# A change to a kernel

A Trainium2 kernel in raw Bass. Each change is traced through the code before it is run; then its result is given, and at the end why.

## The inputs

The reference program's inputs, by name, type and shape:

~~~text
L0_attn_x: float32 [2, 512, 256]
L0_attn_Wq: float32 [256, 256]
L0_attn_bq: float32 [256]
L0_attn_Wk: float32 [64, 256]
L0_attn_bk: float32 [64]
L0_attn_Wv: float32 [64, 256]
L0_attn_bv: float32 [64]
L0_attn_Wo: float32 [256, 256]
L0_attn_bo: float32 [256]
L0_ffn_w_gate: float32 [256, 8]
L0_ffn_w1: float32 [8, 256, 1024]
L0_ffn_w2: float32 [8, 1024, 256]
L0_c: float32 [2, 256]
L0_wmod: float32 [256, 1536]
~~~

## The kernel

This version passes the check below. Parts that the changes do not touch are left out, as marked.

~~~python
from contextlib import ExitStack
import concourse.bass as bass
from concourse import mybir
F32 = mybir.dt.float32
BF16 = mybir.dt.bfloat16
I32 = mybir.dt.int32
ALU = mybir.AluOpType
ACT = mybir.ActivationFunctionType
AX_X = mybir.AxisListType.X
P = 128
def adaln_attention_moe_kernel(nc, x, c_t, wmod, wkqv_t, bkq, bv, wo_t, bo, w_gate, w1, w2,
                               rope_cos, rope_sin, rope_rot, out):
    B = c_t.shape[1]
    S, D = x.shape
    T = S // B
    HD = 8
    HQ = D // HD
    HKV = bv.shape[0] // HD
    G = HQ // HKV
    NG = B * HKV
    E, _, F = w1.shape
    CAP = S // E
    DC = D // P
    NT = S // P
    TB = T // P
    FT = F // P
    CH = 6
# ... lines 28 to 33 stand in the diff
    SHIFT_ROW = 96
    BROWS = SHIFT_ROW + 2
    SLOTS = 4
    SCALE = float(HD) ** -0.5
# ... lines 38 to 45 stand in the diff
        def sem(name):
            return ctx.enter_context(nc.semaphore(name))
        bank = [ctx.enter_context(nc.psum_tensor(f"bank{i}", [P, 512], F32)) for i in range(8)]
        max_bank, exp_bank, o_bank, tr_bank = bank[0:4], bank[4:6], bank[6], bank[7]
# ... lines 50 to 52 left out
        PROJ_BANK = [4, 5, 3, 6, 4, 5]
        ROT_BANK = [7, 2, 0, 7, 7, 7]
        ROWS_BANK = [4, 5, 1, 7]
        X_BANK = [0, 1, 4, 5]
        CHUNK = DC * F
        wbuf = sb("experts", [P, 2 * E * CHUNK], F32)
        pbuf = sb("probs", [P, 2 * G * T], F32)
        qx = sb("qx", [P, SLOTS, G, T], BF16)
        kx = sb("kx", [P, SLOTS, T], BF16)
        xres = sb("x", [P, NT, D], F32)
        vx = sb("vx", [P, NG, TB * (HD + 1)], F32)
        vs = sb("vs", [P, SLOTS, TB, HD + 1], F32)
        attn = sb("attn", [P, B * DC, TB, P], F32)
        rows = sb("mod_rows", [P, 4, B, D], F32)
        osb = sb("o_sbuf", [P, T], F32)
        wo_sb = sb("wo", [P, DC, D], F32)
        wg_sb = sb("w_gate", [P, DC, E], F32)
# ... lines 70 to 72 left out
        ident = sb("ident", [P, P], F32)
        ident_h = sb("ident_h", [P, P], BF16)
        before = sb("before", [P, P], BF16)
        ones_h = sb("ones_h", [P, P], BF16)
# ... lines 77 to 88 left out
        rden = sb("rden", [P, TB, G], F32)
        expert_no = sb("expert_no", [P, NT, E], F32)
        g_work = sb("g_work", [P, 2, NT, E], F32)
        g_one = sb("g_one", [P, 8, NT], F32)
        onehot = sb("onehot", [P, NT, E], BF16)
# ... lines 94 to 100 stand in the diff
            at[0] += words
            assert at[0] <= 2 * E * CHUNK
            return wbuf[:, at[0] - words:at[0]]
        wmod_sb = early(DC * CH * D).rearrange("p (c n) -> p c n", c=DC)
# ... lines 105 to 112 left out
        b1_parts = [early(PARTS * T // 2).bitcast(BF16).rearrange("p (a t) -> p a t", a=PARTS)
                    for _ in range(3)]
        cos_sb, sin_sb = early(T), early(T)
        rot_sb = sb("rot", [P, P], F32)
        tile_words, tile_parts = b0_words + b1_words, b0_parts + b1_parts
# ... lines 118 to 134 stand in the diff
                 for e in range(E)]
        w1_v = w1.rearrange("e (c p) f -> e p c f", p=P)
        w2_v = w2.rearrange("e (t p) d -> e p t d", p=P)
        x_v = x.rearrange("(t p) d -> p t d", p=P)
        out_v = out.rearrange("(t p) d -> p t d", p=P)
# ... lines 140 to 150 left out
        c_in, wmod_in, wmod_rest_in, wkqv_in, bias_in, rope_in, wo_in = map(
# ... lines 152 to 155 left out
        routed_zero, zeros_done, o_clear, row_one = map(
            sem, ("routed_zero", "zeros_done", "o_clear", "row_one"))
# ... lines 158 to 164 left out
        rot_read, rot_copied, vx_done = map(sem, ("rot_read", "rot_copied", "vx_done"))
        split_by_dve, split_by_pool = sem("split_by_dve"), sem("split_by_pool")
        kx_written, qx_written = sem("kx_written"), sem("qx_written")
        kx_by_pool, qx_by_pool = sem("kx_by_pool"), sem("qx_by_pool")
        rows_in_dram, q0_written = sem("rows_in_dram"), sem("q0_written")
        q1_written = sem("q1_written")
        vo_bias_in = sem("vo_bias_in")
        rows_done, rows_copied = sem("rows_done"), sem("rows_copied")
        xg_done = sem("xg_done")
        dve_step, pool_step = sem("dve_step"), sem("pool_step")
        qk_in = [sem(f"qk_in{u}") for u in range(SLOTS)]
        shift_in = [sem(f"shift_in{u}") for u in range(SLOTS)]
        a_done, max_done, b_done, exp_done, pv_done = map(
            sem, ("a_done", "max_done", "b_done", "exp_done", "pv_done"))
        neg_hi, neg_done, negT_done, shift_saved = map(
# ... lines 180 to 199 stand in the diff
        def _(sp):
            sp.dma_start(cT[:], c_t.rearrange("(c p) b -> p c b", p=P)).then_inc(c_in, 16)
            sp.dma_start(xres[:, 0:TB, :], x_v[:, 0:TB, :]).then_inc(x_in[0], 16)
            wmod_v = wmod.rearrange("(c p) n -> p c n", p=P)
            sp.dma_start(wmod_sb[:, :, 0:2 * D], wmod_v[:, :, 0:2 * D]).then_inc(wmod_in, 16)
# ... lines 205 to 211 left out
            sp.dma_start(xres[:, TB:, :], x_v[:, TB:, :]).then_inc(x_in[1], 16)
            sp.dma_start(wmod_sb[:, :, 2 * D:], wmod_v[:, :, 2 * D:]).then_inc(wmod_rest_in, 16)
            sp.dma_start(bv_sb[:], bv.rearrange("(a n) -> a n", a=1).to_broadcast([P, HKV * HD])).then_inc(vo_bias_in, 16)
# ... lines 215 to 226 left out
            sp.dma_start(qx[0:ROWS, 0, :, :], qx_dram[0:G].rearrange("i r t -> r i t")).then_inc(qk_in[0], 16)
            sp.dma_start(q_rows(0, G, Q_ENDS[0]), q_parts(0, G, Q_ENDS[0])).then_inc(q1_written, 16)
            sp.wait_ge(split_by_dve, 2 * PARTS)
            sp.dma_start(q_rows(0, Q_ENDS[0], Q_ENDS[1]), q_parts(0, Q_ENDS[0], Q_ENDS[1])).then_inc(qx_written, 16)
            def load_group(g, u):
                sp.dma_start(kx[0:ROWS, u, :], kx_dram[g]).then_inc(qk_in[u], 16)
                sp.dma_start(qx[0:ROWS, u, :, :],
                             qx_dram[bass.ds(g * G, G)].rearrange("i r t -> r i t")).then_inc(qk_in[u], 16)
# ... lines 235 to 237 left out
            sp.wait_ge(q1_written, 16)
            load_group(1, 1)
            sp.wait_ge(qx_written, 16)
# ... lines 241 to 247 stand in the diff
                        sp.wait_ge(b_done, 16 * g)
                    load_group(g + 3, v)
# ... lines 250 to 255 stand in the diff
                else:
                    sp.dma_start(wbuf[:, bass.ds(g * CHUNK, CHUNK)].rearrange("p (t d) -> p t d", t=FT),
                                 w2_v[2 * it + v // 2]).then_inc(w_in[1], 16)
            period(-1, 3)
            with sp.Fori(0, TURNS) as it:
# ... lines 261 to 280 stand in the diff
            def link(ins):
                step[0] += 1
                ins.then_inc(pool_step, 1)
                pool.wait_ge(pool_step, step[0])
            link(nc.gpsimd.memset(ident[:], 0.0))
            nc.gpsimd.affine_select(out=ident[:], in_=ident[:], compare_op=ALU.not_equal, fill=1.0,
                                    base=0, pattern=[[-1, P]], channel_multiplier=1).then_inc(ident_done, 1)
# ... lines 288 to 291 left out
            for b in range(B):
                ts = slice(b * TB, (b + 1) * TB)
# ... lines 294 to 300 left out
            nc.gpsimd.affine_select(out=before[:], in_=ones_h[:], compare_op=ALU.is_gt, fill=0.0,
                                    base=0, pattern=[[1, P]], channel_multiplier=-1).then_inc(masks_done, 1)
            pool.wait_ge(masks_done, 1)
            nc.gpsimd.iota(expert_no[:], pattern=[[0, NT], [-1, E]], base=E, channel_multiplier=0,
                           allow_small_or_imprecise_dtypes=True).then_inc(masks_done, 1)
# ... lines 306 to 333 left out
            for m in (0, 3):
                gate = rows[:, m].rearrange("p b d -> p (b d)")
# ... lines 336 to 339 left out
                link(nc.gpsimd.tensor_tensor(gate, gate, sign, ALU.mult))
            for b in range(B):
                link(nc.gpsimd.tensor_tensor(ga_bo[:, b], rows[:, 0, b], bo_sb[:], ALU.mult))
                for t in range(b * TB, (b + 1) * TB):
                    nc.gpsimd.tensor_tensor(xres[:, t], xres[:, t], ga_bo[:, b], ALU.add).then_inc(xg_done, 1)
# ... lines 345 to 375 stand in the diff
            nc.scalar.activation(c_exp[:], cT[:], ACT.Exp, scale=-1.0).then_inc(c_exp_done, 1)
            def modulate(b):
                act.wait_ge(mod_saved, 2)
# ... lines 379 to 393 left out
            def copy_rows(k):
                b, half = k // 2, k % 2
# ... lines 396 to 418 left out
            def period(it, v):
                g = 4 * it + 1 + v
                for j in range(TB):
                    for i in range(G):
                        act.wait_ge(b_done, 16 * g + 4 * j + i + 1)
                        if i == 0 and not (v == 3 and isinstance(it, int) and j < 2):
                            act.wait_ge(pv_done, 4 * g + j - 1)
                        nc.scalar.activation(probs[:, j % 2, i, :], exp_bank[i % 2][:], ACT.Exp,
                                             scale=SCALE).then_inc(exp_done, 1)
                        if (j, i) == (0, 1) and not (v == 3 and isinstance(it, int)):
                            save_o(4 * g)
            def save_o(steps):
                act.wait_ge(pv_done, steps)
                nc.scalar.copy(osb[:], o_bank[:]).then_inc(o_saved, 1)
            period(-1, 3)
            with act.Fori(0, TURNS) as it:
                for v in range(SLOTS):
                    period(it, v)
# ... lines 437 to 454 stand in the diff
                    if e >= 2 and k == 0:
                        act.wait_ge(y_done, e - 1)
                    nc.scalar.activation(
                        gelu[:, e % 2, k * FT // 2:(k + 1) * FT // 2, :].rearrange("p f s -> p (f s)"),
                        bank[2 * (e % 2) + k][:], ACT.Gelu_apprx_tanh).then_inc(gelu_done, 1)
        @block.vector
        def _(dve):
            step = [0]
            def link(ins):
                step[0] += 1
                ins.then_inc(dve_step, 1)
                dve.wait_ge(dve_step, step[0])
# ... lines 467 to 475 left out
            def norm_stats(b, done, round):
                for t in range(b * TB, (b + 1) * TB):
                    nc.vector.bn_stats(stats[:, t, :], xres[:, t, :]).then_inc(stats_done, 1)
                dve.wait_ge(stats_done, TB * (B * round + b + 1))
                for t in range(b * TB, (b + 1) * TB):
                    ins = nc.vector.bn_aggr(meanvar[:, t, :], stats[:, t, :])
                link(ins)
                ts = slice(b * TB, (b + 1) * TB)
                nc.vector.tensor_scalar(rstd[:, ts], meanvar[:, ts, 1], EPS, None, ALU.add).then_inc(done, 1)
# ... lines 485 to 557 left out
            def norm(g, it, u):
                dve.wait_ge(oT_done, g + 1)
                o = tr_bank[:].rearrange("p (q i c) -> p q i c", q=TB, i=G)
                nc.vector.reciprocal(rden[:], o[:, :, :, HD]).then_inc(rden_done, 1)
                dve.wait_ge(rden_done, g + 1)
                nc.vector.tensor_tensor(
                    attn[:, it, :, u * G * HD:(u + 1) * G * HD].rearrange("p q (i d) -> p q i d", i=G),
                    o[:, :, :, 0:HD], rden[:].unsqueeze(3).to_broadcast([P, TB, G, HD]),
                    ALU.mult).then_inc(norm_done, 1)
            def period(it, v, second=True, third=True):
                g = 4 * it + 1 + v
                first = isinstance(it, int) and it == -1
                for j in range(TB):
                    ahead, jj, take = 1 + j // 2, (j + 2) % TB, (second, third)[j // 2]
                    if j == 2 and take:
                        dve.wait_ge(neg_done, g + 1)
                    for i in range(G):
                        if take:
                            take_max(16 * (g + ahead) + 4 * jj + i + 1, (v + 1 + ahead) % 2, 4 * i + jj, i)
                        if (j, i) == (1, 2) and not first:
                            norm(g - 1, it, v)
                        if (j, i) == (1, 3) and second:
                            split_max(g + 1, (v + 2) % 2)
                        if (j, i) == (2, 0) and second:
                            save_shift(g + 1, (v + 2) % 2, None if first else v, it + 1)
                        if (j, i) == (3, 2) and second:
                            copy_v(g + 1, (v + 2) % SLOTS)
# ... lines 585 to 596 left out
            period(-1, 3)
            with dve.Fori(0, TURNS) as it:
                for v in range(SLOTS):
# ... lines 600 to 621 stand in the diff
                link(nc.vector.tensor_tensor(h2[:, ts], h2[:, ts],
                                             rows[:, 2, b].unsqueeze(1).to_broadcast([P, TB, D]), ALU.mult))
                nc.vector.tensor_tensor(h2[:, ts], h2[:, ts],
# ... lines 625 to 673 stand in the diff
                for _ in range(times):
                    nc.tensor.matmul(bank[to][:, 0:blocks * P].rearrange("p (t q) -> p t q", t=blocks), ident[:],
                                     ident[:].unsqueeze(1).to_broadcast([P, blocks, P]), start=True, stop=True)
# ... lines 677 to 680 left out
            for m in range(2):
                for c in range(DC):
                    col = (m * DC + c) * B
                    for k in range(DC):
                        last = nc.tensor.matmul(bank[7][:, col:col + B],
# ... lines 686 to 688 left out
            def transpose_x(b):
                for c in range(DC):
                    for t in range(TB):
                        if c == 0:
                            pe.wait_ge(xn_done, TB * b + t + 1)
                        last = nc.tensor.transpose(bank[X_BANK[DC * b + c]][:, t * P:(t + 1) * P],
                                                   xn[:, TB * b + t, c * P:(c + 1) * P], ident[:])
                    last.then_inc(xT_done, 1)
            def project(n):
                b, r, lo = n // B_TILES, TILE_ROWS[n], n % B_TILES * P
                for c in range(DC):
                    last = nc.tensor.matmul(bank[PROJ_BANK[n]][0:r, :], wkqv_sb[:, c, lo:lo + r],
# ... lines 701 to 770 left out
            def exp_scores(slot, j, i, free):
                if free is not None:
                    pe.wait_ge(exp_done, free)
                nc.tensor.matmul(exp_bank[i % 2][:], kx[0:BROWS, slot, j * P:(j + 1) * P],
                                 qx[0:BROWS, slot, i, :], start=True, stop=True).then_inc(b_done, 1)
            def values(steps, slot, j):
                pe.wait_ge(exp_done, 4 * steps)
                for i in range(G):
                    last = nc.tensor.matmul(o_bank[32 * i:32 * i + HD + 1, :], vs[:, slot, j, :],
                                            probs[:, j % 2, i, :], start=(j == 0), stop=(j == TB - 1))
                last.then_inc(pv_done, 1)
            def transpose_max():
                nc.tensor.transpose(tr_bank[0:2 * G * TB, 0:P // 2].bitcast(BF16),
                                    negparts[:].rearrange("p a n -> p (a n)"), ident_h[:]).then_inc(negT_done, 1)
            def transpose_o():
# ... lines 786 to 792 stand in the diff
                if v == 3:
                    pe.wait_ge(rows_in_dram, it + 2)
                for j in range(TB):
# ... lines 796 to 798 left out
                    if j == 2 and take:
                        pe.wait_ge(qk_in[mslot], 32 * (it + (3 + v) // 4 + 1))
# ... lines 801 to 812 left out
                    if j == 1:
# ... lines 814 to 816 left out
                        else:
                            pe.wait_ge(o_saved, g)
                            if isinstance(it, int) and not second:
                                pe.wait_ge(norm_done, g - 1)
# ... lines 821 to 823 left out
                    if j == 2 and second:
                        pe.wait_ge(neg_done, g + 2)
                        if not first:
                            pe.wait_ge(norm_done, g)
                        transpose_max()
                    if j > 0:
                        values(4 * g + j, slot, j - 1)
                    elif not first:
                        values(4 * g, v % SLOTS, TB - 1)
# ... lines 833 to 838 stand in the diff
            pe.wait_ge(biased, 3)
            pe.wait_ge(rot_read, 2)
            pe.wait_ge(rot_copied, 1)
# ... lines 842 to 855 left out
            keep_clock(2, to=5)
            period(-1, 3)
            with pe.Fori(0, TURNS) as it:
# ... lines 859 to 925 stand in the diff
                        for c in range(DC):
                            last = nc.tensor.matmul(bank[2 * (e % 2) + k][:, f * P:(f + 1) * P],
                                                    w1_sb[e][:, c, f0:f0 + P],
                                                    routedT[:, c, e * CAP:(e + 1) * CAP],
                                                    start=(c == 0), stop=(c == DC - 1))
                    last.then_inc(h_done, 1)
            def expert_out(e):
                pe.wait_ge(gelu_done, 2 * e + 2)
                if e >= 2:
                    pe.wait_ge(y_saved, e - 1)
                for f in range(FT):
                    last = nc.tensor.matmul(bank[4 + e % 2][:, 0:D], gelu[:, e % 2, f, :], w2_sb[e][:, f, :],
                                            start=(f == 0), stop=(f == FT - 1))
                last.then_inc(y_done, 1)
            hidden(0)
            for e in range(E):
# ... lines 942 to 947 stand in the diff
    import concourse.bacc as bacc
    from concourse.bass_utils import run_bass_kernel_spmd
    a = {k: np.asarray(v) for k, v in dict(
# ... lines 951 to 953 left out
    B, T, D = a["x"].shape
    HD = 8
# ... lines 956 to 980 left out
~~~

## The check

Each version is built for the chip and then run in the instruction-level simulator with its race detector on. The run must end, and the outputs must be finite and agree with the reference within bounds. A version can fail by a data race, a semaphore race, a deadlock, NaN or inf, wrong values, a read of memory that it has not written, or a refusal by the build. The simulator fills memory that was never written with NaN and refuses most reads of bytes that still belong to an earlier tile. The race detector takes semaphore waits and drains, with what follows from them, as order. Queue order serves between TensorE's matmuls and transposes, except in the row-tile case below; on another engine it does not order a compute instruction's write after an earlier compute instruction's read, whatever the distance. It also counts as data races, when nothing orders them, two engines on one PSUM bank and 32-partition quadrant, reads included; two matmuls from different row tiles of one tiling mode into one bank and quadrant; and two Pool instructions in which different Q7 cores both read or both write the same 16 partitions, the cores being counted from each operand's start partition. A wait on an engine's compute instruction covers its earlier compute instructions. Most reads of SBUF or PSUM bytes last written under another tensor's name are refused, padding included.

## Change 1, to the kernel above

~~~diff
--- before.py
+++ after.py
@@ -28,6 +28,7 @@
     EPS = 1e-5
     GATE_MIN = 0.25
     FAR = 4 * S
+    TAGS = 4
     PARTS = 3
     COMBOS = PARTS * PARTS
     ROWS = COMBOS * HD
@@ -38,8 +39,8 @@
     assert (P, T, TB, G, DC, CAP, NG % SLOTS) == (128, 512, 4, 4, 2, P, 0)
     qx_dram = nc.dram_tensor("qx_scratch", (B * HQ, HD * COMBOS, T), BF16, kind="Internal").ap()
     kx_dram = nc.dram_tensor("kx_scratch", (NG, HD * COMBOS, T), BF16, kind="Internal").ap()
-    routed_dram = nc.dram_tensor("routed_scratch", (E * CAP, D), F32, kind="Internal").ap()
-    expert_dram = nc.dram_tensor("expert_scratch", (E * CAP, D), F32, kind="Internal").ap()
+    routed_dram = nc.dram_tensor("routed_scratch", (E * CAP, D + TAGS), F32, kind="Internal").ap()
+    x1_dram = nc.dram_tensor("x1_scratch", (S, D), F32, kind="Internal").ap()
     with ExitStack() as ctx:
         def sb(name, shape, dt):
             return ctx.enter_context(nc.sbuf_tensor("sb_" + name, shape, dt))
@@ -94,7 +95,8 @@
         gate_e, is_top = g_work[:, 0], g_work[:, 1]
         one = sb("one", [P, 1], F32)
         ga_bo = sb("ga_bo", [P, B, D], F32)
-        zeros_row = sb("zeros_row", [P, D], F32)
+        zeros_row = sb("zeros_row", [P, D + TAGS], F32)
+        token_of = sb("token_of", [P, E], I32)
         slot_i = sb("slot_i", [P, NT], I32)
         at = [6 * CHUNK]
         def early(words):
@@ -118,17 +120,21 @@
         xn = pbuf[:, 0:S * D // P].rearrange("p (t d) -> p t d", t=NT)
         hT = attn[:].rearrange("p a b c -> p (a b c)").rearrange("p (c s) -> p c s", c=DC)
         HALF = S * D // P
-        attnT = pbuf[:, 0:HALF].rearrange("p (a t) -> p a t", a=B * DC)
-        h2 = pbuf[:, HALF:2 * HALF].rearrange("p (t d) -> p t d", t=NT)
+        h2_at = 2 * (E - 1) * CHUNK + HALF // B
+        h2x = wbuf[:, h2_at:h2_at + NT * (D + TAGS)].rearrange("p (t d) -> p t d", t=NT)
+        h2 = h2x[:, :, 0:D]
+        attnT = [w.rearrange("p (c t) -> p c t", c=DC) for w in
+                 (wbuf[:, 2 * (E - 1) * CHUNK:h2_at], pbuf[:, 3 * HALF // 2:2 * HALF])]
         qx_words = qx[:].rearrange("p a b c -> p (a b c)").bitcast(F32)
-        h2T = qx_words[:, 0:HALF].rearrange("p (c s) -> p c s", c=DC)
-        routed = qx_words[:, HALF:2 * HALF].rearrange("p (e d) -> p e d", e=E)
+        h2T = qx_words[:, 0:HALF].rearrange("p (b c s) -> p b c s", b=B, c=DC)
+        gelu = qx_words[:, HALF:2 * HALF].rearrange("p (a f s) -> p a f s", a=2, f=FT)
+        gain, share = (kx[:].rearrange("p a b -> p (a b)").bitcast(F32)[:, k * D:(k + 1) * D] for k in range(2))
+        x1_slots = vx[:].rearrange("p g c -> p (g c)")[:, 0:2 * D].rearrange("p (a d) -> p a d", a=2)
+        y_slots = osb[:, :].rearrange("p (a d) -> p a d", a=2)
+        routed = pbuf[:, 0:E * (D + TAGS)].rearrange("p (e d) -> p e d", e=E)
         routedT = hT
-        gelu = pbuf[:, 0:HALF].rearrange("p (a f s) -> p a f s", a=2, f=FT)
-        picked = qx_words[:, 0:HALF].rearrange("p (t d) -> p t d", t=NT)
-        expert_sb = osb[:, :].rearrange("p (a d) -> p a d", a=2)
         probs = pbuf[:].rearrange("p (a i t) -> p a i t", a=2, i=G)
-        y_work = osb[:].rearrange("p (t d) -> p t d", t=2)
+        y_work = ga_bo[:]
         w1_sb = [wbuf[:, 2 * e * CHUNK:(2 * e + 1) * CHUNK].rearrange("p (c f) -> p c f", c=DC)
                  for e in range(E)]
         w2_sb = [wbuf[:, (2 * e + 1) * CHUNK:(2 * e + 2) * CHUNK].rearrange("p (t d) -> p t d", t=FT)
@@ -180,20 +186,24 @@
             sem, ("neg_hi", "neg_done", "negT_done", "shift_saved"))
         vs_done, o_saved, oT_done, rden_done, norm_done = map(
             sem, ("vs_done", "o_saved", "oT_done", "rden_done", "norm_done"))
-        h2_norm, rT_by_dve, rT_by_act = map(
-            sem, ("h2_norm", "rT_by_dve", "rT_by_act"))
+        h2_norm, rT_saved, gate_tagged = map(
+            sem, ("h2_norm", "rT_saved", "gate_tagged"))
         w_in = [sem(f"w_in{k}") for k in range(2)]
-        aT_done, aT_saved, wo_done, wo_read = map(sem, ("aT_done", "aT_saved", "wo_done", "wo_read"))
-        var2_done, rstd2_done, h2_done, h2T_done, h2T_saved = map(
-            sem, ("var2_done", "rstd2_done", "h2_done", "h2T_done", "h2T_saved"))
+        aT_done, aT_by_dve, aT_by_act, wo_done, wo_read = map(
+            sem, ("aT_done", "aT_by_dve", "aT_by_act", "wo_done", "wo_read"))
+        var2_done, rstd2_done, h2_done, h2T_done, h2T_by_dve, h2T_by_act = map(
+            sem, ("var2_done", "rstd2_done", "h2_done", "h2T_done", "h2T_by_dve", "h2T_by_act"))
         logits_done, gate_sub, gate_exp, onehot_done, count_done = map(
             sem, ("logits_done", "gate_sub", "gate_exp", "onehot_done", "count_done"))
         slots_done, scattered, rT_done = map(sem, ("slots_done", "scattered", "rT_done"))
-        routed_in = [sem(f"routed_in{k}") for k in range(2)]
+        routed_in = [sem(f"routed_in{k}") for k in range(E // 2)]
+        w7_in, tags_done = sem("w7_in"), sem("tags_done")
         h_done, gelu_done, y_done, y_saved = map(sem, ("h_done", "gelu_done", "y_done", "y_saved"))
+        x1_done, x1_written, x1_out = map(sem, ("x1_done", "x1_written", "x1_out"))
+        token_done, slots_clear, gain_done, y_scaled = map(
+            sem, ("token_done", "slots_clear", "gain_done", "y_scaled"))
+        x1_in = [sem(f"x1_in{k}") for k in range(2)]
         y_out = [sem(f"y_out{k}") for k in range(2)]
-        picked_zero, final_done, out_done = map(sem, ("picked_zero", "final_done", "out_done"))
-        picked_in = [sem(f"picked_in{t}") for t in range(NT)]
         block = ctx.enter_context(nc.Block())
         TURNS = (NG - 4) // SLOTS
         @block.sync
@@ -241,7 +251,7 @@
             load_group(2, 2)
             sp.wait_ge(shift_saved, 1)
             load_shift(0, 0)
-            def period(it, v, load=True, shift=True):
+            def period(it, v, load=True, shift=True, expert=True):
                 g = 4 * it + 1 + v
                 if load:
                     if not isinstance(it, int):
@@ -250,6 +260,8 @@
                 if shift:
                     sp.wait_ge(shift_saved, g + 2)
                     load_shift((v + 2) % 2, (v + 2) % SLOTS)
+                if not expert:
+                    return
                 if v % 2:
                     sp.dma_start(wbuf[:, bass.ds(g * CHUNK, CHUNK)].rearrange("p (c f) -> p c f", c=DC),
                                  w1_v[2 * it + (1 + v) // 2]).then_inc(w_in[0], 16)
@@ -261,20 +273,21 @@
                 for v in range(SLOTS):
                     period(it, v)
             period(TURNS, 0, load=False)
-            period(TURNS, 1, load=False)
-            period(TURNS, 2, load=False, shift=False)
+            period(TURNS, 1, load=False, expert=False)
+            x1_v = x1_dram.rearrange("(t p) d -> p t d", p=P)
+            for b in range(B):
+                ts = slice(b * TB, (b + 1) * TB)
+                sp.wait_ge(x1_done, TB // 2 * (b + 1))
+                sp.dma_start(x1_v[:, ts, :], xres[:, ts, :]).then_inc(x1_written, 16)
+                sp.dma_start(out_v[:, ts, :], xres[:, ts, :]).then_inc(x1_out, 16)
             sp.wait_ge(scattered, 16 * NT)
-            for half in range(2):
-                es = slice(half * E // 2, (half + 1) * E // 2)
+            for pair in range(E // 2):
+                es = slice(2 * pair, 2 * pair + 2)
                 sp.dma_start(routed[:, es, :],
-                             routed_dram.rearrange("(e p) d -> p e d", p=P)[:, es, :]).then_inc(routed_in[half], 16)
-            for e in range(E):
-                sp.wait_ge(y_saved, e + 1)
-                sp.dma_start(expert_dram[e * CAP:(e + 1) * CAP, :], expert_sb[:, e % 2, :]).then_inc(y_out[e % 2], 16)
-            for k in range(NT // 2):
-                sp.wait_ge(final_done, k + 1)
-                sp.dma_start(out_v[:, 2 * k:2 * k + 2, :], picked[:, 2 * k:2 * k + 2, :]).then_inc(out_done, 16)
-            sp.wait_ge(out_done, 16 * (NT // 2))
+                             routed_dram.rearrange("(e p) d -> p e d", p=P)[:, es, :]).then_inc(routed_in[pair], 16)
+            sp.dma_start(w1_sb[E - 1], w1_v[E - 1]).then_inc(w7_in, 16)
+            sp.dma_start(w2_sb[E - 1], w2_v[E - 1]).then_inc(w7_in, 16)
+            sp.wait_ge(x1_out, 16 * B)
         @block.gpsimd
         def _(pool):
             step = [0]
@@ -345,31 +358,50 @@
                     pool.wait_ge(xg_done, t + 1)
             nc.gpsimd.memset(zeros_row[:], 0.0).then_inc(zeros_done, 1)
             pool.wait_ge(zeros_done, 1)
+            link(nc.gpsimd.memset(h2x[:, :, D:], 0.0))
+            nc.gpsimd.iota(h2x[:, :, D:D + 1], pattern=[[-P, NT], [0, 1]], base=FAR, channel_multiplier=-1,
+                           allow_small_or_imprecise_dtypes=True).then_inc(tags_done, 1)
+            pool.wait_ge(tags_done, 1)
             pool.dma_start(routed_dram.rearrange("(p e) d -> p e d", p=P),
-                           zeros_row[:].unsqueeze(1).to_broadcast([P, E, D])).then_inc(routed_zero, 16)
+                           zeros_row[:].unsqueeze(1).to_broadcast([P, E, D + TAGS])).then_inc(routed_zero, 16)
             for b in range(B):
                 ts = slice(b * TB, (b + 1) * TB)
                 pool.wait_ge(var2_done, b + 1)
                 nc.gpsimd.tensor_tensor(rstd[:, ts], rstd[:, ts], minus_half[:, ts],
                                         ALU.pow).then_inc(rstd2_done, 1)
                 pool.wait_ge(rstd2_done, b + 1)
-            pool.wait_ge(routed_zero, 16)
-            pool.wait_ge(slots_done, 1)
-            pool.wait_ge(h2_done, B)
-            for t in range(NT):
+                if b == 0:
+                    pool.wait_ge(routed_zero, 16)
+                pool.wait_ge(h2_done, b + 1)
+                pool.wait_ge(slots_done, b + 1)
+                for t in range(b * TB, (b + 1) * TB):
+                    pool.indirect_dma_start(
+                        routed_dram[:, :], bass.IndirectOffsetOnAxis(ap=slot_i[:, t:t + 1], axis=0),
+                        h2x[:, t, :], None, bounds_check=E * CAP - 1, oob_is_err=False).then_inc(scattered, 16)
+            pool.wait_ge(vs_done, NG)
+            nc.gpsimd.memset(x1_slots, 0.0).then_inc(slots_clear, 1)
+            pool.wait_ge(slots_clear, 1)
+            pool.wait_ge(x1_written, 16 * B)
+            def gather(e):
+                pool.wait_ge(token_done, e // 2 + 1)
+                if e >= 2:
+                    pool.wait_ge(y_scaled, e - 1)
                 pool.indirect_dma_start(
-                    routed_dram[:, :], bass.IndirectOffsetOnAxis(ap=slot_i[:, t:t + 1], axis=0),
-                    h2[:, t, :], None, bounds_check=E * CAP - 1, oob_is_err=False).then_inc(scattered, 16)
-            pool.wait_ge(logits_done, 1)
-            nc.gpsimd.memset(picked, 0.0).then_inc(picked_zero, 1)
-            pool.wait_ge(picked_zero, 1)
+                    x1_slots[:, e % 2, :], None, x1_dram[:, :],
+                    bass.IndirectOffsetOnAxis(ap=token_of[:, e:e + 1], axis=0),
+                    bounds_check=S - 1, oob_is_err=False).then_inc(x1_in[e % 2], 16)
+            gather(0)
+            gather(1)
+            pool.wait_ge(x1_out, 16 * B)
+            for e in range(E):
+                pool.wait_ge(y_scaled, e + 1)
+                pool.indirect_dma_start(
+                    out[:, :], bass.IndirectOffsetOnAxis(ap=token_of[:, e:e + 1], axis=0),
+                    y_slots[:, e % 2, :], None, bounds_check=S - 1, oob_is_err=False).then_inc(y_out[e % 2], 16)
+                if e + 2 < E:
+                    gather(e + 2)
             for k in range(2):
                 pool.wait_ge(y_out[k], 16 * (E // 2))
-            for t in range(NT):
-                pool.indirect_dma_start(
-                    picked[:, t, :], None, expert_dram[:, :],
-                    bass.IndirectOffsetOnAxis(ap=slot_i[:, t:t + 1], axis=0),
-                    bounds_check=E * CAP - 1, oob_is_err=False).then_inc(picked_in[t], 16)
         @block.scalar
         def _(act):
             act.wait_ge(c_in, 16)
@@ -437,18 +469,16 @@
             for v in range(3):
                 period(TURNS, v)
             save_o(4 * NG)
-            for k in range(B * DC):
-                act.wait_ge(aT_done, k + 1)
-                nc.scalar.copy(attnT[:, k, :], bank[k][:]).then_inc(aT_saved, 1)
-            for b in range(B):
-                for c in range(DC):
-                    act.wait_ge(h2T_done, DC * b + c + 1)
-                    nc.scalar.copy(h2T[:, c, b * T:(b + 1) * T], bank[DC * b + c][:]).then_inc(h2T_saved, 1)
-            act.wait_ge(gate_sub, 1)
-            nc.scalar.activation(gate_e, gate_e, ACT.Exp).then_inc(gate_exp, 1)
-            for c in range(DC):
-                act.wait_ge(rT_done, DC + c + 1)
-                nc.scalar.copy(routedT[:, c, S // 2:], bank[2 + c][:]).then_inc(rT_by_act, 1)
+            act.wait_ge(aT_done, 4)
+            nc.scalar.copy(attnT[1][:, 1, :], bank[0][:]).then_inc(aT_by_act, 1)
+            def gate_exps(b):
+                act.wait_ge(gate_sub, b + 1)
+                e_b = gate_e[:, b * TB:(b + 1) * TB]
+                nc.scalar.activation(e_b, e_b, ACT.Exp).then_inc(gate_exp, 1)
+            gate_exps(0)
+            act.wait_ge(h2T_done, 3)
+            nc.scalar.copy(h2T[:, 1, 0, :], bank[0][:]).then_inc(h2T_by_act, 1)
+            gate_exps(1)
             for e in range(E):
                 for k in range(2):
                     act.wait_ge(h_done, 2 * e + k + 1)
@@ -600,22 +630,19 @@
                     period(it, v)
             period(TURNS, 0)
             period(TURNS, 1, third=False)
-            period(TURNS, 2, second=False, third=False)
-            norm(NG - 1, TURNS, 3)
-            for k in range(NT // 2):
+            def residual(k, from_bank):
                 b = 2 * k // TB
                 dve.wait_ge(wo_done, k + 1)
                 if k == 0:
                     dve.wait_ge(xg_done, NT)
-                y = bank[4 + k][:].rearrange("p (t d) -> p t d", t=2)
+                y = bank[from_bank][:].rearrange("p (t d) -> p t d", t=2)
                 ts = slice(2 * k, 2 * k + 2)
-                nc.vector.tensor_tensor(y_work[:], y, rows[:, 0, b].unsqueeze(1).to_broadcast([P, 2, D]),
+                nc.vector.tensor_tensor(y_work, y, rows[:, 0, b].unsqueeze(1).to_broadcast([P, 2, D]),
                                         ALU.mult).then_inc(wo_read, 1)
                 dve.wait_ge(wo_read, k + 1)
-                link(nc.vector.tensor_tensor(xres[:, ts, :], xres[:, ts, :], y_work[:], ALU.add))
-                if k % 2 == 1:
-                    norm_stats(b, var2_done, 1)
-            for b in range(B):
+                nc.vector.tensor_tensor(xres[:, ts, :], xres[:, ts, :], y_work, ALU.add).then_inc(x1_done, 1)
+                dve.wait_ge(x1_done, k + 1)
+            def modulate_rows(b):
                 ts = slice(b * TB, (b + 1) * TB)
                 normalise(b, h2, rstd2_done, h2_norm)
                 dve.wait_ge(h2_norm, TB * (b + 1))
@@ -625,49 +652,100 @@
                                         rows[:, 1, b].unsqueeze(1).to_broadcast([P, TB, D]),
                                         ALU.add).then_inc(h2_done, 1)
             def over_e(ap):
-                return ap.unsqueeze(2).to_broadcast([P, NT, E])
-            top, total, best, place, number, keep, gate = (g_one[:, k] for k in range(7))
-            logits = bank[4][:, 0:NT * E].rearrange("p (t e) -> p t e", e=E)
-            dve.wait_ge(logits_done, 1)
-            link(nc.vector.tensor_reduce(top, logits, AX_X, ALU.max))
-            nc.vector.tensor_tensor(gate_e, logits, over_e(top), ALU.subtract).then_inc(gate_sub, 1)
-            dve.wait_ge(gate_exp, 1)
-            link(nc.vector.tensor_reduce(total, gate_e, AX_X, ALU.add))
-            link(nc.vector.reciprocal(total, total))
-            link(nc.vector.tensor_tensor(gate_e, gate_e, over_e(total), ALU.mult))
-            link(nc.vector.tensor_reduce(gate, gate_e, AX_X, ALU.max))
-            link(nc.vector.tensor_tensor(is_top, gate_e, over_e(gate), ALU.is_equal))
-            link(nc.vector.tensor_tensor(is_top, is_top, expert_no[:], ALU.mult))
-            link(nc.vector.tensor_reduce(best, is_top, AX_X, ALU.max))
-            nc.vector.tensor_tensor(onehot[:], is_top, over_e(best), ALU.is_equal).then_inc(onehot_done, 1)
-            dve.wait_ge(count_done, 1)
-            counts = bank[5][:, 0:NT * E].rearrange("p (t e) -> p t e", e=E)
-            dve.wait_ge(onehot_done, 1)
-            link(nc.vector.tensor_tensor(is_top, counts, onehot[:], ALU.mult))
-            link(nc.vector.tensor_reduce(place, is_top, AX_X, ALU.add))
-            link(nc.vector.tensor_scalar(keep, place, float(CAP), None, ALU.is_lt))
-            link(nc.vector.tensor_tensor(gate, gate, keep, ALU.mult))
-            link(nc.vector.tensor_scalar(number, best, -float(CAP), float(E * CAP), ALU.mult, ALU.add))
-            link(nc.vector.tensor_tensor(place, place, number, ALU.add))
-            link(nc.vector.tensor_scalar(keep, keep, -float(FAR), float(FAR), ALU.mult, ALU.add))
-            nc.vector.tensor_tensor(slot_i[:], place, keep, ALU.add).then_inc(slots_done, 1)
+                return ap.unsqueeze(2).to_broadcast([P, TB, E])
+            def of_batch(b):
+                ts = slice(b * TB, (b + 1) * TB)
+                return [gate_e[:, ts], is_top[:, ts]] + [g_one[:, k, ts] for k in range(7)]
+            def start_gates(b):
+                gates, tops, top, total, best, place, number, keep, gate = of_batch(b)
+                logits = bank[2][:, 0:TB * E].rearrange("p (t e) -> p t e", e=E)
+                dve.wait_ge(logits_done, b + 1)
+                link(nc.vector.tensor_reduce(top, logits, AX_X, ALU.max))
+                nc.vector.tensor_tensor(gates, logits, over_e(top), ALU.subtract).then_inc(gate_sub, 1)
+            def choose(b):
+                gates, tops, top, total, best, place, number, keep, gate = of_batch(b)
+                dve.wait_ge(gate_exp, b + 1)
+                link(nc.vector.tensor_reduce(total, gates, AX_X, ALU.add))
+                link(nc.vector.reciprocal(total, total))
+                link(nc.vector.tensor_tensor(gates, gates, over_e(total), ALU.mult))
+                link(nc.vector.tensor_reduce(gate, gates, AX_X, ALU.max))
+                link(nc.vector.tensor_tensor(tops, gates, over_e(gate), ALU.is_equal))
+                link(nc.vector.tensor_tensor(tops, tops, expert_no[:, b * TB:(b + 1) * TB], ALU.mult))
+                link(nc.vector.tensor_reduce(best, tops, AX_X, ALU.max))
+                nc.vector.tensor_tensor(onehot[:, b * TB:(b + 1) * TB], tops, over_e(best),
+                                        ALU.is_equal).then_inc(onehot_done, 1)
+                link(nc.vector.tensor_scalar(number, best, -float(CAP), float(E * CAP), ALU.mult, ALU.add))
+            def place_tokens(b):
+                gates, tops, top, total, best, place, number, keep, gate = of_batch(b)
+                ts = slice(b * TB, (b + 1) * TB)
+                dve.wait_ge(count_done, b + 1)
+                counts = bank[3][:, 0:TB * E].rearrange("p (t e) -> p t e", e=E)
+                dve.wait_ge(onehot_done, b + 1)
+                link(nc.vector.tensor_tensor(tops, counts, onehot[:, ts], ALU.mult))
+                link(nc.vector.tensor_reduce(place, tops, AX_X, ALU.add))
+                link(nc.vector.tensor_scalar(keep, place, float(CAP), None, ALU.is_lt))
+                dve.wait_ge(tags_done, 1)
+                nc.vector.tensor_tensor(h2x[:, ts, D + 1 + b], gate, keep, ALU.mult).then_inc(gate_tagged, 1)
+                link(nc.vector.tensor_tensor(place, place, number, ALU.add))
+                link(nc.vector.tensor_scalar(keep, keep, -float(FAR), float(FAR), ALU.mult, ALU.add))
+                nc.vector.tensor_tensor(slot_i[:, ts], place, keep, ALU.add).then_inc(slots_done, 1)
             for c in range(DC):
-                dve.wait_ge(rT_done, c + 1)
-                nc.vector.tensor_copy(routedT[:, c, 0:S // 2], bank[c][:]).then_inc(rT_by_dve, 1)
+                dve.wait_ge(aT_done, c + 1)
+                nc.vector.tensor_copy(attnT[0][:, c, :], bank[c][:]).then_inc(aT_by_dve, 1)
+            residual(0, 2)
+            residual(1, 3)
+            norm_stats(0, var2_done, 1)
+            period(TURNS, 2, second=False, third=False)
+            modulate_rows(0)
+            for c in range(DC):
+                dve.wait_ge(h2T_done, c + 1)
+                nc.vector.tensor_copy(h2T[:, 0, c, :], bank[c][:]).then_inc(h2T_by_dve, 1)
+            dve.wait_ge(aT_done, 3)
+            nc.vector.tensor_copy(attnT[1][:, 0, :], bank[3][:]).then_inc(aT_by_dve, 1)
+            start_gates(0)
+            norm(NG - 1, TURNS, 3)
+            choose(0)
+            place_tokens(0)
+            residual(2, 4)
+            residual(3, 5)
+            norm_stats(1, var2_done, 1)
+            modulate_rows(1)
+            dve.wait_ge(h2T_done, 4)
+            nc.vector.tensor_copy(h2T[:, 1, 1, :], bank[1][:]).then_inc(h2T_by_dve, 1)
+            start_gates(1)
+            choose(1)
+            place_tokens(1)
+            def take_routed(pair):
+                es = slice(2 * pair, 2 * pair + 2)
+                dve.wait_ge(routed_in[pair], 16)
+                nc.vector.tensor_scalar(token_of[:, es], routed[:, es, D], -1.0, float(FAR),
+                                        ALU.mult, ALU.add).then_inc(token_done, 1)
+                dve.wait_ge(rT_done, pair + 1)
+                nc.vector.tensor_copy(routedT[:, :, 2 * pair * CAP:2 * (pair + 1) * CAP],
+                                      bank[6 + pair % 2][:].rearrange("p (c s) -> p c s", c=DC)
+                                      ).then_inc(rT_saved, 1)
+            take_routed(0)
+            take_routed(1)
             for e in range(E):
+                g0, g1 = routed[:, e, D + 1:D + 2], routed[:, e, D + 2:D + 3]
+                if e > 0:
+                    dve.wait_ge(y_scaled, e)
+                nc.vector.tensor_scalar(share, rows[:, 3, 0], g0, None, ALU.mult).then_inc(gain_done, 1)
+                dve.wait_ge(gain_done, 2 * e + 1)
+                nc.vector.scalar_tensor_tensor(out=gain, in0=rows[:, 3, 1], scalar=g1, in1=share,
+                                               op0=ALU.mult, op1=ALU.add).then_inc(gain_done, 1)
+                dve.wait_ge(gain_done, 2 * e + 2)
                 dve.wait_ge(y_done, e + 1)
                 if e >= 2:
                     dve.wait_ge(y_out[e % 2], 16 * (e // 2))
-                nc.vector.tensor_copy(expert_sb[:, e % 2, :], bank[4 + e % 2][:, 0:D]).then_inc(y_saved, 1)
-            for t in range(NT):
-                dve.wait_ge(picked_in[t], 16)
-                link(nc.vector.scalar_tensor_tensor(out=picked[:, t], in0=picked[:, t], scalar=gate[:, t:t + 1],
-                                                    in1=rows[:, 3, t // TB], op0=ALU.mult, op1=ALU.mult))
-                last = nc.vector.tensor_tensor(picked[:, t], picked[:, t], xres[:, t], ALU.add)
-                if t % 2:
-                    last.then_inc(final_done, 1)
-                else:
-                    link(last)
+                nc.vector.tensor_tensor(y_slots[:, e % 2, :], bank[4 + e % 2][:, 0:D], gain,
+                                        ALU.mult).then_inc(y_saved, 1)
+                dve.wait_ge(y_saved, e + 1)
+                dve.wait_ge(x1_in[e % 2], 16 * (e // 2 + 1))
+                nc.vector.tensor_tensor(y_slots[:, e % 2, :], y_slots[:, e % 2, :], x1_slots[:, e % 2, :],
+                                        ALU.add).then_inc(y_scaled, 1)
+                if e < 2:
+                    take_routed(e + 2)
         @block.tensor
         def _(pe):
             def keep_clock(times, to=3, blocks=4):
@@ -786,7 +864,62 @@
                 for q in range(TB):
                     last = nc.tensor.transpose(tr_bank[:, q * P:(q + 1) * P], osb[:, q * P:(q + 1) * P], ident[:])
                 last.then_inc(oT_done, 1)
-            def period(it, v, second=True, third=True):
+            def transpose_attn(k, to):
+                for q in range(TB):
+                    last = nc.tensor.transpose(bank[to][:, q * P:(q + 1) * P], attn[:, k, q, :], ident[:])
+                last.then_inc(aT_done, 1)
+            def wo_product(k, to):
+                b = 2 * k // TB
+                for t in range(2 * k, 2 * k + 2):
+                    q = t % TB
+                    for c in range(DC):
+                        last = nc.tensor.matmul(bank[to][:, (t % 2) * D:(t % 2 + 1) * D],
+                                                attnT[b][:, c, q * P:(q + 1) * P], wo_sb[:, c, :],
+                                                start=(c == 0), stop=(c == DC - 1))
+                last.then_inc(wo_done, 1)
+            def transpose_h2(b):
+                pe.wait_ge(h2_done, b + 1)
+                for c in range(DC):
+                    for t in range(TB):
+                        last = nc.tensor.transpose(bank[c][:, t * P:(t + 1) * P],
+                                                   h2[:, TB * b + t, c * P:(c + 1) * P], ident[:])
+                    last.then_inc(h2T_done, 1)
+            def logits(b):
+                for t in range(TB):
+                    for c in range(DC):
+                        last = nc.tensor.matmul(bank[2][:, t * E:(t + 1) * E], h2T[:, b, c, t * P:(t + 1) * P],
+                                                wg_sb[:, c, :], start=(c == 0), stop=(c == DC - 1))
+                last.then_inc(logits_done, 1)
+            def count(b):
+                pe.wait_ge(onehot_done, b + 1)
+                nc.tensor.matmul(bank[3][:, 0:TB * E], before[:],
+                                 onehot[:, b * TB:(b + 1) * TB, :].rearrange("p t e -> p (t e)"),
+                                 start=True, stop=False)
+                for t in range(b * TB + TB - 1):
+                    first = max(t + 1 - b * TB, 0)
+                    last = nc.tensor.matmul(
+                        bank[3][:, first * E:TB * E].rearrange("p (t e) -> p t e", e=E), ones_h[:],
+                        onehot[:, t:t + 1, :].to_broadcast([P, TB - first, E]), start=False,
+                        stop=(t == b * TB + TB - 2))
+                last.then_inc(count_done, 1)
+            def first_batch(piece):
+                if piece == 0:
+                    pe.wait_ge(max_done, 4 * TB * NG)
+                    pe.wait_ge(norm_done, NG // B)
+                    for c in range(DC):
+                        transpose_attn(c, c)
+                elif piece == 1:
+                    pe.wait_ge(wo_in, 32)
+                    pe.wait_ge(aT_by_dve, DC)
+                    wo_product(0, 2)
+                elif piece == 2:
+                    wo_product(1, 3)
+                elif piece == 5:
+                    transpose_h2(0)
+                    pe.wait_ge(wo_read, 2)
+                    pe.wait_ge(norm_done, NG // B + TB)
+                    transpose_attn(2, 3)
+            def period(it, v, second=True, third=True, piece=None):
                 g = 4 * it + 1 + v
                 first = isinstance(it, int) and it == -1
                 slot = (v + 1) % SLOTS
@@ -833,6 +966,8 @@
                     for_exp(2)
                     for_max(3)
                     for_exp(3)
+                    if piece is not None and piece + j >= 0:
+                        first_batch(piece + j)
             pe.wait_ge(consts, 3)
             pe.wait_ge(masks_done, 2)
             pe.wait_ge(qk_in[0], 32)
@@ -859,67 +994,51 @@
                 for v in range(SLOTS):
                     period(it, v)
             period(TURNS, 0)
-            period(TURNS, 1, third=False)
-            period(TURNS, 2, second=False, third=False)
+            period(TURNS, 1, third=False, piece=-2)
+            period(TURNS, 2, second=False, third=False, piece=2)
             values(4 * NG, 3, TB - 1)
+            pe.wait_ge(h2T_by_dve, DC)
+            logits(0)
             pe.wait_ge(o_saved, NG)
             pe.wait_ge(norm_done, NG - 1)
             transpose_o()
             pe.wait_ge(norm_done, NG)
-            for k in range(B * DC):
-                for q in range(TB):
-                    last = nc.tensor.transpose(bank[k][:, q * P:(q + 1) * P], attn[:, k, q, :], ident[:])
-                last.then_inc(aT_done, 1)
-            pe.wait_ge(wo_in, 32)
-            for k in range(NT // 2):
-                b = 2 * k // TB
-                if k % 2 == 0:
-                    pe.wait_ge(aT_saved, DC * (b + 1))
-                for t in range(2 * k, 2 * k + 2):
-                    q = t % TB
-                    for c in range(DC):
-                        last = nc.tensor.matmul(bank[4 + k][:, (t % 2) * D:(t % 2 + 1) * D],
-                                                attnT[:, DC * b + c, q * P:(q + 1) * P], wo_sb[:, c, :],
-                                                start=(c == 0), stop=(c == DC - 1))
-                last.then_inc(wo_done, 1)
-            for b in range(B):
-                pe.wait_ge(h2_done, b + 1)
-                pe.wait_ge(aT_saved, DC * B)
+            transpose_attn(3, 0)
+            pe.wait_ge(aT_by_dve, DC + 1)
+            count(0)
+            pe.wait_ge(aT_by_act, 1)
+            pe.wait_ge(exp_done, 4 * TB * NG)
+            wo_product(2, 4)
+            wo_product(3, 5)
+            transpose_h2(1)
+            pe.wait_ge(h2T_by_dve, DC + 1)
+            pe.wait_ge(h2T_by_act, 1)
+            pe.wait_ge(gate_sub, 1)
+            logits(1)
+            pe.wait_ge(slots_done, 1)
+            count(1)
+            def transpose_routed(pair):
+                pe.wait_ge(routed_in[pair], 16)
+                if pair >= 2:
+                    pe.wait_ge(rT_saved, pair - 1)
                 for c in range(DC):
-                    for t in range(TB):
-                        last = nc.tensor.transpose(bank[DC * b + c][:, t * P:(t + 1) * P],
-                                                   h2[:, TB * b + t, c * P:(c + 1) * P], ident[:])
-                    last.then_inc(h2T_done, 1)
-                pe.wait_ge(h2T_saved, DC * (b + 1))
-                pe.wait_ge(wo_read, NT // 2)
-                for t in range(b * TB, (b + 1) * TB):
-                    for c in range(DC):
-                        last = nc.tensor.matmul(bank[4][:, t * E:(t + 1) * E], h2T[:, c, t * P:(t + 1) * P],
-                                                wg_sb[:, c, :], start=(c == 0), stop=(c == DC - 1))
-            last.then_inc(logits_done, 1)
-            pe.wait_ge(onehot_done, 1)
-            nc.tensor.matmul(bank[5][:, 0:NT * E], before[:], onehot[:].rearrange("p t e -> p (t e)"),
-                             start=True, stop=False)
-            for t in range(NT - 1):
-                last = nc.tensor.matmul(
-                    bank[5][:, (t + 1) * E:NT * E].rearrange("p (t e) -> p t e", e=E), ones_h[:],
-                    onehot[:, t:t + 1, :].to_broadcast([P, NT - 1 - t, E]), start=False, stop=(t == NT - 2))
-            last.then_inc(count_done, 1)
-            for half in range(2):
-                pe.wait_ge(routed_in[half], 16)
-                for c in range(DC):
-                    for k in range(E // 2):
-                        last = nc.tensor.transpose(bank[2 * half + c][:, k * P:(k + 1) * P],
-                                                   routed[:, half * E // 2 + k, c * P:(c + 1) * P], ident[:])
-                    last.then_inc(rT_done, 1)
-            pe.wait_ge(slots_done, 1)
-            pe.wait_ge(rT_by_dve, DC)
-            pe.wait_ge(rT_by_act, DC)
+                    for k in range(2):
+                        last = nc.tensor.transpose(bank[6 + pair % 2][:, (2 * c + k) * P:(2 * c + k + 1) * P],
+                                                   routed[:, 2 * pair + k, c * P:(c + 1) * P], ident[:])
+                last.then_inc(rT_done, 1)
+            transpose_routed(0)
+            transpose_routed(1)
+            pe.wait_ge(slots_done, 2)
+            pe.wait_ge(wo_read, NT // 2)
             for k in range(2):
-                pe.wait_ge(w_in[k], 16 * E)
+                pe.wait_ge(w_in[k], 16 * (E - 1))
             def hidden(e):
+                if e % 2 == 0:
+                    pe.wait_ge(rT_saved, e // 2 + 1)
                 if e >= 2:
                     pe.wait_ge(gelu_done, 2 * e - 2)
+                if e == E - 1:
+                    pe.wait_ge(w7_in, 32)
                 for k in range(2):
                     for f in range(FT // 2):
                         f0 = (k * FT // 2 + f) * P
@@ -942,6 +1061,8 @@
                 if e + 1 < E:
                     hidden(e + 1)
                 expert_out(e)
+                if e < 2:
+                    transpose_routed(e + 2)
 def kernel(L0_attn_x, L0_attn_Wq, L0_attn_bq, L0_attn_Wk, L0_attn_bk, L0_attn_Wv, L0_attn_bv, L0_attn_Wo,
            L0_attn_bo, L0_ffn_w_gate, L0_ffn_w1, L0_ffn_w2, L0_c, L0_wmod):
     import numpy as np
~~~

### Trace

1. Hunks in diff order.
- Constants: `TAGS = 4`; `routed_dram` rows become D+4 wide; `x1_dram` replaces `expert_dram`; `zeros_row` widens and `token_of` is new.
- Views: `h2x` and `attnT[0]` move into the last expert's part of `wbuf`; `attnT[1]` is the last quarter of `pbuf`; `h2T` and `gelu` lie in qx, `gain`/`share` in kx, `x1_slots` in vx, `y_slots` in osb, `routed` in pbuf, `y_work` in ga_bo.
- Semaphores: per-batch, per-pair and tag semaphores are added; the `picked` set goes.
- SP: expert 7's loads leave the periods and follow the scatter under `w7_in`; x1 goes to DRAM and out.
- Pool: tag column, per-batch scatter, gather of x1, scatter to out.
- ACT: one attnT copy, one h2T copy, two gate exps.
- DVE: batch 0's epilogue is woven into the last periods; per-expert gain, product and sum follow.
- PE: `first_batch(piece)` is woven into periods `(TURNS, 1)` and `(TURNS, 2)`; the rest follows per batch.

2. Sizes. The assert gives T=512, TB=4, G=4, DC=2, CAP=128, so D=256. Two `attnT` views and tag columns D+1 and D+2 fit B=2: S=1024, E=8, NT=8, HALF=2048. HKV=D/HD/G=8, so NG=16 and TURNS=3. FT/2·128 columns per bank and gelu's half of qx fit FT=8, CHUNK=2048. `pbuf` has 2·4·512=4096 words; `wbuf` has 32768.

3. Do the wbuf views fit? `h2_at` = 28672+1024 = 29696, and h2x ends at 29696+8·260 = 31776, below 32768. Both lie in expert 7's chunks 14 and 15. SP's unexpanded loads would have been g=14 and g=15; `expert=False` removes the first and the deleted period the second, so each `w_in` reaches 16·7, matching `16 * (E - 1)`. The late loads stand behind `sp.wait_ge(scattered, 16 * NT)`, and every scatter follows its h2. attnT[0] is read by wo products, which precede h2 through `wo_done`. Whether the Pool's early tag memset meets a still-read `early` buffer depends on lines left out.

4. Tags: the iota gives 4096−128t−p, and `token_of` = 4096−tag = 128t+p. Zero-filled empty slots give 4096, above `S - 1`, and are skipped in both directions. `x1_slots` was memset first, so skipped rows are finite. The tag columns are written before `gate_tagged`, since DVE waits `tags_done`. Scatter waits `slots_done`, whose DVE instruction comes after the gate write, and a wait covers earlier instructions. This part holds.

5. Scatter to `out` after the plain `x1_out` store: Pool has `pool.wait_ge(x1_out, 16 * B)` before the first. The gather has `x1_written` in full. `y_out` parity counts 16·(e//2) for reuse of `y_slots`: at e=2, 16 from e=0; at e=7, 48 from 1, 3 and 5. Closed.

6. PE banks. Piece 0 writes banks 0 and 1 after `max_done` 256 and `norm_done` 8. Products go to banks 2 and 3, also score banks covered by `max_done`. `transpose_attn(2, 3)` follows `wo_read` 2; count(0) in bank 3 follows `aT_by_dve` 3. `transpose_attn(3, 0)` follows `h2T_by_dve` 2; `transpose_h2(1)` follows `aT_by_act` 1 for bank 0. Banks 4 and 5 wait for `exp_done` 256. Banks 6 and 7 follow `o_saved` 16 and `norm_done` 16. No conflict among these.

7. `attnT[1]` against `probs`. `pbuf[:, 3 * HALF // 2:2 * HALF]` is words 3072 to 4095. `probs` is (a i t) with strides 2048, 512, 1: word 3072 is a=1, i=2. Thus `attnT[1][:, 0, :]` is exactly `probs[:, 1, 2, :]`, and `attnT[1][:, 1, :]` is `probs[:, 1, 3, :]`. Are both dead when written?

8. Last use of probs[1]. In `period(TURNS, 2)`, g=15. At j=3 ACT writes `probs[:, 1, i, :]` for i=0..3, giving exp_done 253 to 256. In that trip PE issues `values(4 * g + j, slot, j - 1)`, which is j=2 and reads probs[0]. The read of probs[1] is `values(4 * NG, 3, TB - 1)`, after the whole period; it waits exp_done 256 and its i=2 matmul reads words 3072..3583.

9. The ACT copy into the second half waits `act.wait_ge(aT_done, 4)`. The fourth increment is `transpose_attn(3, 0)`, issued on PE after those values; a wait on it covers them. That half is ordered.

10. The DVE copy into the first half: `dve.wait_ge(aT_done, 3)` then `tensor_copy(attnT[1][:, 0, :], bank[3][:])`. The third increment is `transpose_attn(2, 3)`, in `piece == 5`. With `piece=2` the trips run 2, 3, 4, 5, so piece 5 ends trip j=3, before `values(4 * NG, 3, TB - 1)`. On PE the order is transpose, then the read. The wait therefore covers nothing of the read.

11. Could another DVE wait order it? Before the copy DVE runs `period(TURNS, 2)`, `modulate_rows(0)` and the two h2T copies. `h2T_done` 1 and 2 come from `transpose_h2(0)`, earlier in the same piece 5. Piece 5 itself waits `h2_done` 1, signalled at the end of `modulate_rows(0)`, so no unseen wait before that signal can depend on work PE issues after piece 5 without a deadlock. After it stand only the printed waits. `start_gates(0)` waits `logits_done`, which does follow the values, but it comes after the copy. `norm(NG - 1, ...)` comes later still.

12. So the PE read of probs[1][2] and the DVE write of the same words have no order. PE needs no DVE signal to start those values, nor does DVE wait on `pv_done` 64. The lines leave this open whatever the timing. If DVE wins, attention values would also be wrong, but the race detector reports the missing order itself.

13. Remaining places. h2T[0] takes words 0..1023, qx slot 0, while the last group uses slot 3. gain and share in kx come after all scores through PE waits. `y_work` in ga_bo waits `xg_done` 8. `routed` in pbuf starts after the scatter, which follows the last values through `slots_done`. `vx` is cleared after `vs_done` 16. Operands are legal: DVE takes one PSUM tensor at most per instruction, and Pool and DMA touch none. No refusal or cycle shows.

14. Weighing: the unordered write of `attnT[1][:, 0, :]` over `probs[:, 1, 2, :]` exists on every schedule; wrong values are only its possible consequence. The tag memset over early buffers rests on unseen lines and ranks below. The forecast is a data race.

Verdict before the run: it fails with a data race (chance of passing: 6 in 100).

### Result

The version failed with a data race.

~~~text
RaceCondition: Single-core race (core 0)
WRITE(sb_probs) without proper synchronization with prior op READ(sb_probs) which is PE instruction #953, but this WRITE is only synchronized with PE instructions through #950.
Prior Instruction I-3208 :  PE Matmult out=[dt.float32@bank6_set+32768:[[512, 9], [1, 512]]] in=[dt.float32@sb_probs_set+3072:[[4096, 128], [1, 512]], dt.float32@sb_vs_set+135:[[144, 128], [1, 9]]] start_tensor_calc=False stop_tensor_calc=True tile_size=(128, 32) tile_position=(0, 64) 
Current Instruction I-1802 : DVE TensorCopy wait:S[aT_done]>=3 out=[dt.float32@sb_probs_set+3072:[[4096, 128], [1, 512]]] in=[dt.float32@bank3_set:[[512, 128], [1, 512]]]  update:S[aT_by_dve]++1
~~~

## Trying a fix

Steps 7 to 12 found it: PE #953, reading `sb_probs+3072`, is the i=2 matmul of `values(4 * NG, 3, TB - 1)`; the DVE copy's `aT_done` 3 reaches only PE #950. A `pv_done` 64 wait covers the readers without moving the transpose.

~~~diff
--- before.py
+++ after.py
@@ -702,4 +702,5 @@
                 nc.vector.tensor_copy(h2T[:, 0, c, :], bank[c][:]).then_inc(h2T_by_dve, 1)
             dve.wait_ge(aT_done, 3)
+            dve.wait_ge(pv_done, 4 * NG)
             nc.vector.tensor_copy(attnT[1][:, 0, :], bank[3][:]).then_inc(aT_by_dve, 1)
             start_gates(0)
~~~

The 64th `pv_done` follows every attention read of `probs`, and through `exp_done` 256 also the ACT writes there. Those last values need nothing that DVE signals after the new wait, so no cycle arises, and no later increment of `pv_done` exists. The ACT copy already follows them through `aT_done` 4. The main risk is a second fault in the later epilogue, or between the tag columns and early buffers in lines left out. Chance of passing: 77 in 100.

The patched version passed the check.

The run confirms that the order is now there and that the rest of the change passes the check; the patched version was not run on a chip. The patch cures the fault. It gives up the overlap of this one copy with the last `values`. Because PE raises `pv_done` 64 after `aT_done` 3, the older wait is now implied by the new one. The copy could instead stand after `start_gates(0)`, whose wait for `logits_done` 1 follows the last `values` (not run).

## Why change 1 failed

The rule is the check's: semaphore waits count as order, and of the signalling engine's own instructions a wait covers only those up to that increment, with what they were ordered after.

Before the change `attnT` also lay in `pbuf`, over `probs`. ACT wrote it after `aT_done`, and PE issued all of those transposes after the last `values`. Weaving `transpose_attn(2, 3)` into the period put its increment ahead of the read.

A chip could be harmed: by the Trainium skill's architecture page, engines synchronise only through semaphores, so the copy may replace probabilities before PE reads them (not run).

The trace in hindsight. The forecast was right. Step 10 decided it; steps 7, 8 and 11 give the words and close the other waits.

Step 12 is false in "PE needs no DVE signal to start those values": piece 5, earlier on the same queue, waits for `h2_done` 1, `wo_read` 2 and `norm_done` 12. What is missing is any order between the read and the copy, in either direction.

Step 3 left the tag memset over early buffers open, on left-out lines. The patched version keeps that memset and its place, which settles it for the checker only. Its pass likewise supports the other reuses closed in steps 3 to 6 and 13. The trace named no firm second fault.

To carry over. When an epilogue is woven into a pipeline and its buffers alias the pipeline's, find the last reader of those bytes in each reader's queue. Then check that some order ahead of the new write, by a wait or a drain, directly or through other engines, follows that read. A semaphore value raised before the read does not give that order.
